# A change to a kernel

A Trainium2 kernel in raw Bass. Each change is traced through the code before it is run; then its result is given, and at the end why.

## The inputs

From the reference program:

~~~python
kernel_name = 'mk_adj_preln_d4_adj_256_df95b5'
~~~

The reference program's inputs, by name, type and shape:

~~~text
x: float32 [16, 1024, 256]
adj: int32 [16, 1024, 1024]
L0_gnn_Wq: float32 [256, 256]
L0_gnn_bq: float32 [256]
L0_gnn_Wk: float32 [256, 256]
L0_gnn_bk: float32 [256]
L0_gnn_Wv: float32 [256, 256]
L0_gnn_bv: float32 [256]
L0_gnn_Wo: float32 [256, 256]
L0_gnn_bo: float32 [256]
L1_gnn_W_msg: float32 [256, 256]
L1_gnn_W_upd: float32 [256, 256]
L1_gnn_bias: float32 [256]
L2_gnn_W: float32 [256, 256]
L2_gnn_a1: float32 [32]
L2_gnn_a2: float32 [32]
L2_gnn_edge_emb: float32 [50, 8]
L2_gnn_ln_gamma: float32 [256]
L2_gnn_ln_beta: float32 [256]
L3_gnn_W: float32 [256, 256]
L3_gnn_a: float32 [512, 1]
~~~

## The kernel

This version passes the check below. Parts that the changes do not touch are left out, as marked.

~~~python
from contextlib import ExitStack
import numpy as np
import concourse.bass as bass
from concourse import mybir
class Steps:
    def __init__(self, engine, semaphore):
        self.engine, self.semaphore, self.count = engine, semaphore, 0
    def did(self, instruction):
        instruction.then_inc(self.semaphore, 1)
        self.count += 1
        return self.count
    def after(self, count):
        self.engine.wait_ge(self.semaphore, count)
def build_program(nc, x_dram, adj_dram, w, out_dram):
    f32, f16, bf16, i32 = mybir.dt.float32, mybir.dt.float16, mybir.dt.bfloat16, mybir.dt.int32
    ALU, ACT, AX = mybir.AluOpType, mybir.ActivationFunctionType, mybir.AxisListType
    B, N, D = x_dram.shape
    P = 128
    NT = N // P
    DT = D // P
    H = 8
    HD = D // H
    HG = 4
    NG = H // HG
    NH = N // 512
# ... lines 26 to 31 left out
    STEP = 2.0 ** 60
# ... lines 33 to 35 left out
    EARLY = 4
# ... lines 37 to 39 left out
    SINGLES = 2
    PAIRS = (NT - SINGLES) // 2
    OPS = SINGLES + PAIRS
    ctx = ExitStack()
    with ctx:
        def sb(name, shape, dt):
            return ctx.enter_context(nc.sbuf_tensor(name, shape, dt))
# ... lines 47 to 49 left out
        hT = sb("hT", [P, DT, N], f32)
        adjN = sb("adjN", [P, NT, N], f16)
        adjT = sb("adjT", [P, NT, N], f16)
        maskN = sb("maskN", [P, NT, N], bf16)
        headpairs = sb("headpairs", [P, 8192], f32)
# ... lines 55 to 57 left out
        zbuf = sb("zbuf", [P, 3, N], f32)
        pbuf = sb("pbuf", [P, 3, N], f32)
        pairs16 = headpairs[:, :].bitcast(f16)
        QP = pairs16[:, 0:H * N].rearrange("p (h n) -> p h n", h=H)
        KP = pairs16[:, H * N:2 * H * N].rearrange("p (h n) -> p h n", h=H)
        MHW = 258
# ... lines 64 to 70 stand in the diff
        chosen = wide[:, :].bitcast(f16).rearrange("p (b t n) -> p b t n", b=2, t=NT)
        step = zbuf[:, :, :].bitcast(bf16).rearrange("p b (q n) -> p b q n", q=2)
        s1_rows = qkparts[0:2 * H, 0:N]
        bigV, smallV = x_next, V
        partH, partL = (m[:, :, :].bitcast(f16).rearrange("p t n -> p (t n)")[:, 0:NT * H * 2 * HW]
# ... lines 76 to 85 left out
        bv_b, bo_b, b1_b, gam_b, bet_b = (sb(n, [P, D], f32) for n in
                                          ("bv_b", "bo_b", "b1_b", "gam_b", "bet_b"))
        bq_c, bk_c = sb("bq_c", [P, DT], f32), sb("bk_c", [P, DT], f32)
        a2_b = sb("a2_b", [P, 2, HD], f32)
        edge_b = sb("edge_b", [P, H], f32)
        both = sb("both", [P, H], f32)
# ... lines 92 to 103 stand in the diff
        bcS = sb("bcS", [P, 2, P], f32)
        deg = sb("deg", [P, NT, 2], f32)
        gmax = sb("gmax", [P, 2 + NH], f32)
# ... lines 107 to 119 left out
        bank = [pair[i // 2][:, (i % 2) * 512:(i % 2) * 512 + 512] for i in range(8)]
# ... lines 121 to 123 left out
        with nc.Block() as block:
            @block.sync
            def _(sp):
                for name, dst in (("L0_gnn_Wq", wq), ("L0_gnn_Wk", wk), ("L0_gnn_Wv", wv),
                                  ("L0_gnn_Wo", wo), ("L1_gnn_W_msg", wmsg), ("L1_gnn_W_upd", wupd),
                                  ("L2_gnn_W", w2), ("L3_gnn_W", w3)):
                    sp.dma_start(dst[:, :, :], w[name].rearrange("(t p) n -> p t n", p=P)).then_inc(w_in, 16)
                sp.wait_ge(w_in, 8 * 16)
            @block.scalar
            def _(act):
# ... lines 134 to 149 left out
            def _(pool):
                nc.gpsimd.memset(nhalf[:, :], -0.5)
                nc.gpsimd.memset(two_c[:, :], 2.0)
                nc.gpsimd.memset(identF[:, :], 0.0).then_inc(ident_set, 1)
                nc.gpsimd.memset(identH[:, :], 0.0).then_inc(ident_set, 1)
# ... lines 155 to 160 left out
            def _(dve):
# ... lines 162 to 164 left out
                nc.vector.tensor_scalar(bq_c[:, :], bq_c[:, :], QSCALE, None, ALU.mult)
                nc.vector.tensor_scalar(bet_b[:, :], bet_b[:, :], -2.0, None, ALU.add)
                nc.vector.tensor_scalar(wq[:, :, :].rearrange("p t d -> p (t d)"),
# ... lines 168 to 173 stand in the diff
                            pbuf[:, c, k * D:(k + 1) * D].rearrange("p (h d) -> p h d", h=H),
                            w2[:, c, :].rearrange("p (h d) -> p h d", h=H),
                            a2_b[:, k, :].unsqueeze(1).to_broadcast([P, H, HD]), ALU.mult))
                        n = steps.did(nc.vector.tensor_tensor(
                            pbuf[:, c, (2 + k) * D:(3 + k) * D],
                            w3[:, c, :], zbuf[:, 0, k * D:(k + 1) * D], ALU.mult))
                steps.after(n)
                for c in range(DT):
                    for k in range(2):
                        nc.vector.tensor_reduce(wa2[:, c, k, :],
                                                pbuf[:, c, k * D:(k + 1) * D].rearrange("p (h d) -> p h d", h=H),
                                                AX.X, ALU.add)
# ... lines 186 to 192 stand in the diff
                 "msg_psum", "msg_hi", "msg_parts", "ones_set", "agg_psum", "upd_psum",
                 "s_rows", "s_cols", "wh_psum", "gmax_ready", "gmax_spread", "theta_ready", "t2_ready", "s1_row", "s1_out",
                 "exp_ready", "lifted", "small_ready", "big_ready", "small_hi", "big_hi", "den_hi", "den_lo",
                 "small_lo", "big_lo",
                 "share_psum", "share_copied", "step_ready", "m_ready", "m_used", "head_psum", "head_read",
                 "hout_ready", "shift0_ready", "shift3_ready", "shift4_ready", "z4_ready", "gamma_done", "y_ready", "y_exp",
                 "a3_psum", "f3_cols", "wh3_psum", "f3_ready", "a3_ready", "e3_ready", "b3_ready",
                 "wh3_copied", "flat_ready", "max_ready", "pu_ready", "g3_ready", "out3_psum", "o_exp",
                 "x_done0", "x_done1", "x_done2", "x_done3", "dve_steps", "out_written"]
        names += [f"adj_in{t}" for t in range(NT)] + [f"{of}_pairs{h}" for of in ("query", "key") for h in range(H)]
        names += [f"s1_in{h}" for h in range(H)]
        for L in range(5):
# ... lines 205 to 211 stand in the diff
            "pv_done": GROUPS, "rden_ready": GROUPS, "sums_spread": GROUPS, "sums_copied": GROUPS, "ctx_ready": GROUPS,
            "projected": NT, "x_done0": NT, "x_done1": NT, "x_done2": NT // 2, "x_done3": NT // 2,
            "masked": NT, "biased": 1, "adjT_psum": NT, "adjT_ready": NT,
            "msg_psum": NT // 2, "msg_hi": NT // 2, "msg_parts": NT // 2, "ones_set": 1, "agg_psum": NT, "upd_psum": NT,
            "s_rows": NH, "s_cols": 1, "wh_psum": NT // 2, "gmax_ready": 1, "gmax_spread": 1, "theta_ready": 1,
            "t2_ready": 1, "s1_row": NH, "exp_ready": 3, "lifted": 1, "small_ready": NT // 2, "big_ready": NT // 2,
# ... lines 218 to 228 left out
        for L in range(5):
            PER_BATCH.update({f"ln_var{L}": NT // 2, f"ln_rstd{L}": NT // 2, f"ln_x{L}": NT, f"ln_psum{L}": NT // 2,
                              f"hT_ready{L}": NT // 2})
        def at(name, b, count):
            return b * PER_BATCH[name] + count
        def unit(u):
# ... lines 235 to 254 stand in the diff
            for t in (2 * k, 2 * k + 1):
                n = steps.did(nc.vector.bn_aggr(meanvar[:, t, :], stats[:, t, :]))
            steps.after(n)
            nc.vector.tensor_scalar(vareps[:, 2 * k:2 * k + 2], meanvar[:, 2 * k:2 * k + 2, 1], EPS, None, ALU.add)\
                .then_inc(S[f"ln_var{L}"], 1)
        def norm_apply(dve, b, L, k, nodes):
            dve.wait_ge(S[f"ln_rstd{L}"], at(f"ln_rstd{L}", b, k + 1))
            for t in (2 * k, 2 * k + 1):
# ... lines 263 to 278 stand in the diff
        def norm_roots(pool, b, L):
            for k in range(NT // 2):
                norm_root(pool, b, L, k)
        def ln_pair(pe, b, L, k, to):
            for t in (2 * k, 2 * k + 1):
# ... lines 284 to 327 stand in the diff
            stack(sp, QP, (QH, QH, QL, QL), 0, S["query_pairs0"])
            sp.wait_ge(S["k_parts"], at("k_parts", b, NH))
            stack(sp, KP, (KH, KL, KH, KL), 0, S["key_pairs0"])
            for h in range(1, HG):
                stack(sp, QP, (QH, QH, QL, QL), h, S[f"query_pairs{h}"])
                stack(sp, KP, (KH, KL, KH, KL), h, S[f"key_pairs{h}"])
        def add_bias(pool, b):
# ... lines 335 to 337 left out
            nc.gpsimd.tensor_tensor(x_next[:, :, :], x_next[:, :, :],
                                    bo_b[:, :].unsqueeze(1).to_broadcast([P, NT, D]), ALU.add).then_inc(S["biased"], 1)
# ... lines 340 to 353 stand in the diff
                    sp.wait_ge(S["agg_psum"], at("agg_psum", b, NT))
                    for h in range(H):
                        sp.dma_start(s1_all[:, h, :], s1_dram[h, :].partition_broadcast(P))\
# ... lines 357 to 363 stand in the diff
                    for k in range(NT // 2):
                        sp.wait_ge(S["x_done3"], at("x_done3", b, k + 1))
                        sp.dma_start(out_r[:, 2 * k:2 * k + 2, :], x[:, 2 * k:2 * k + 2, :])\
                            .then_inc(S["out_written"], 16)
                sp.wait_ge(S["out_written"], at("out_written", B, 0))
            @block.gpsimd
            def _(pool):
                load_adjacency(pool, 0)
                norm_roots(pool, 0, 0)
# ... lines 373 to 379 stand in the diff
                        nc.gpsimd.tensor_tensor(xn[:, two, :], xn[:, two, :],
                                                bet_b[:, :].unsqueeze(1).to_broadcast([P, 2, D]), ALU.add)\
                            .then_inc(S["y_ready"], 1)
                    for k in range(NT // 2 + 2):
                        if k < NT // 2:
                            norm_root(pool, b, 4, k)
                        if k >= 2:
# ... lines 387 to 395 stand in the diff
            @block.scalar
            def _(act):
# ... lines 398 to 406 stand in the diff
                        act.wait_ge(S["z_ready"], at("z_ready", b, u + 1))
                        if u >= 3:
                            act.wait_ge(S["turned"], at("turned", b, 2 * (u - 3) + 2))
                        nc.scalar.activation(pbuf[:, u % 3, :], zbuf[:, u % 3, :], ACT.Exp, bias=nmax[:, u:u + 1],
                                             scale=-1.0, accum_out=den[:, HG * g + r:HG * g + r + 1])\
# ... lines 412 to 440 left out
                    for a in range(NT):
                        if a in (NT - 3, NT - 1):
                            hT_pair(act, b, 2, (a - NT + 3) // 2, 4 + (a - NT + 3) // 2)
                        if a == 0:
                            for h in range(H):
                                act.wait_ge(S[f"query_pairs{h}"], at(f"query_pairs{h}", b, 4 * 16))
                                act.wait_ge(S[f"key_pairs{h}"], at(f"key_pairs{h}", b, 4 * 16))
# ... lines 448 to 450 left out
                    def copy_rows(nh):
                        act.wait_ge(S["s_rows"], at("s_rows", b, nh + 1))
# ... lines 453 to 462 left out
                    def high(done, whole_part, at, k):
                        two = slice(2 * k, 2 * k + 2)
                        nc.scalar.activation(partH[:, two, :, at:at + HD],
                                             whole_part[:, two, :].rearrange("p t (h d) -> p t h d", h=H), ACT.Copy)\
                            .then_inc(done, 1)
# ... lines 468 to 470 left out
                    nc.scalar.activation(partH[:, :, :, HW + HD], v2[:, :, :], ACT.Copy).then_inc(S["den_hi"], 1)
                    act.wait_ge(S["lifted"], at("lifted", b, 1))
                    nc.scalar.activation(partH[:, :, :, HD], b2[:, 1, :, :], ACT.Copy).then_inc(S["den_hi"], 1)
# ... lines 474 to 481 left out
                    for g in range(H * PAIRS):
# ... lines 483 to 487 left out
                        if g >= 3:
                            done = g - 3
                            act.wait_ge(S["m_ready"], at("m_ready", b, done // PAIRS * OPS + SINGLES + done % PAIRS + 1))
                        for q in range(2):
                            last = nc.scalar.activation(step[:, g % 3, q, :], s1_all[:, h, :], ACT.Relu,
                                                        bias=theta[:, 1, j + q, h:h + 1], scale=STEP)
# ... lines 494 to 496 left out
                    def standardise(k):
                        act.wait_ge(S["shift4_ready"], at("shift4_ready", b, k + 1))
# ... lines 499 to 509 stand in the diff
                            .then_inc(S["y_exp"], 1)
                    for k in range(NT // 2 + 1):
                        if k < NT // 2:
# ... lines 513 to 521 stand in the diff
                    nc.scalar.activation(zbuf[:, 0, :], pair[0][:, :], ACT.Exp, bias=f3[:, 1:2])\
                        .then_inc(S["a3_ready"], 1)
# ... lines 524 to 534 left out
                    for k in range(NT // 2):
                        if k < 3:
                            flat(k)
# ... lines 538 to 554 stand in the diff
                            .then_inc(S["o_exp"], 1)
# ... lines 556 to 570 stand in the diff
                        for t in (2 * k, 2 * k + 1):
# ... lines 572 to 580 stand in the diff
                    def late_half(p, half):
                        if half == 0 and p < 6:
                            pe.wait_ge(S["v_ready"], at("v_ready", b, p - 1))
                        elif half == 0:
                            pe.wait_ge(S["q_parts"], at("q_parts", b, NH + p - 5))
                        last = query_key_half(p, half)
                        if half == 1:
                            last.then_inc(S["qk_psum"], 1)
                    def scores(u):
                        g, r = unit(u)
                        h, it = g // NT * HG + r, g % NT
                        if it == 0:
                            pe.wait_ge(S[f"query_pairs{h}"], at(f"query_pairs{h}", b, 4 * 16))
                            pe.wait_ge(S[f"key_pairs{h}"], at(f"key_pairs{h}", b, 4 * 16))
# ... lines 595 to 602 left out
                    def turn(u):
                        pe.wait_ge(S["p_ready"], at("p_ready", b, u + 1))
                        for half in range(2):
                            if u >= 1:
                                pe.wait_ge(S["pt_odd" if half else "pt_even"], at("pt_odd" if half else "pt_even", b, u))
# ... lines 608 to 612 left out
                    def weigh_values(g, quarter):
                        hg = g // NT
                        if quarter == 0:
                            pe.wait_ge(S["pt_even"], at("pt_even", b, units_until(g)))
                            pe.wait_ge(S["pt_odd"], at("pt_odd", b, units_until(g)))
                            if g < 2:
                                pe.wait_ge(S["k_parts"], at("k_parts", b, NH + g + 1))
                            else:
                                pe.wait_ge(S["ctx_ready"], at("ctx_ready", b, g - 1))
                            if g >= NT + 2:
                                pe.wait_ge(S["x_done0"], at("x_done0", b, g - NT - 1))
# ... lines 624 to 637 left out
                    def project_out(g):
                        it = g - NT
# ... lines 640 to 649 left out
                    for u in range(UNITS + 13):
                        if u == 2:
                            pe.wait_ge(S["v_ready"], at("v_ready", b, 2))
                        if u == 9:
                            pe.wait_ge(S["v_ready"], at("v_ready", b, NT // 2))
# ... lines 655 to 681 left out
                    for j in range(NT):
# ... lines 683 to 694 left out
                        project(bank[2 + j % 2][:, 0:D], 1, j, wupd).then_inc(S["upd_psum"], 1)
# ... lines 696 to 707 left out
                    def turn_scores(nh):
                        pe.wait_ge(S["s1_row"], at("s1_row", b, nh + 1))
# ... lines 710 to 742 left out
                    pe.wait_ge(S["s1_row"], at("s1_row", b, NH))
# ... lines 744 to 761 left out
                    for h in range(H - 1):
                        if h < 4:
                            pe.wait_ge(S["share_copied"], at("share_copied", b, 2 * h + 2))
                        else:
                            pe.wait_ge(S["head_read"], at("head_read", b, h // 2 - 1))
                        for j in range(NT):
                            if j < SINGLES:
                                pe.wait_ge(S["m_ready"], at("m_ready", b, h * OPS + j + 1))
                            elif (j - SINGLES) % 2 == 0:
                                pe.wait_ge(S["m_ready"], at("m_ready", b, h * OPS + SINGLES + (j - SINGLES) // 2 + 1))
                            for t in range(NT):
                                last = pick(h, j, t)
                            last.then_inc(S["m_used"], 1)
# ... lines 775 to 780 stand in the diff
                        for j in range(NT):
# ... lines 782 to 788 stand in the diff
                        last.then_inc(S["a3_psum"], 1)
                    def second_cols(t):
                        for c in range(DT):
                            last = nc.tensor.matmul(bank[2][:, t:t + 1], hT[:, c, t * P:(t + 1) * P],
                                                    wa3[:, c, 1:2], start=(c == 0), stop=(c == DT - 1))
                        return last
# ... lines 795 to 800 stand in the diff
                    pe.wait_ge(S["hT_ready3"], at("hT_ready3", b, 2))
                    first_rows(0)
                    ln_pair(pe, b, 3, 3, 7)
# ... lines 804 to 814 left out
                    for j in range(NT):
                        pe.wait_ge(S["g3_ready"], at("g3_ready", b, j + 1))
                        for i in range(NT):
                            last = nc.tensor.matmul(pair[i // 4][:, (i % 4) * D:(i % 4 + 1) * D], PU[:, j, i * P:(i + 1) * P],
                                                    V[:, j, :], start=(j == 0 and i % 2 == 0), stop=(j == NT - 1),
# ... lines 820 to 831 stand in the diff
                dve.wait_ge(S["x_in"], 16)
                for k in range(NT // 2):
                    norm_stats(dve, 0, steps, 0, k, x_next)
                for k in range(NT // 2):
# ... lines 836 to 843 stand in the diff
                    n = steps.did(nc.vector.scalar_tensor_tensor(xh, zbuf[:, k // 2, (k % 2) * 512:(k % 2 + 1) * 512],
                                                                 1.0, xh, ALU.min, ALU.add))
                    steps.after(n)
                    nc.vector.scalar_tensor_tensor(xh, bank[k], 0.0, xh, ALU.max, ALU.add).then_inc(S["x_done3"], 1)
                for b in range(B):
                    def values(k):
                        dve.wait_ge(S["v_psum"], at("v_psum", b, k + 1))
                        nc.vector.tensor_tensor(V[:, 2 * k:2 * k + 2, :], bank[4 + k].rearrange("p (t d) -> p t d", t=2),
                                                bv_b[:, :].unsqueeze(1).to_broadcast([P, 2, D]), ALU.add)\
# ... lines 853 to 858 stand in the diff
                        nc.vector.tensor_tensor_reduce(out=zbuf[:, u % 3, :], in0=pair[u % 2][:, :], in1=maskN[:, it, :],
                                                       scale=-1.0, scalar=3e38, op0=ALU.add, op1=ALU.min,
                                                       accum_out=nmax[:, u:u + 1]).then_inc(S["z_ready"], 1)
                    def turned_even(u):
                        g, r = unit(u)
# ... lines 864 to 868 left out
                    def inverse_sums(g):
                        dve.wait_ge(S["p_ready"], at("p_ready", b, units_until(g)))
                        nc.vector.reciprocal(rden[:, HG * g:HG * g + HG], den[:, HG * g:HG * g + HG]).then_inc(S["rden_ready"], 1)
                    def context(g):
                        hg, it = g // NT, g % NT
                        dve.wait_ge(S["sums_copied"], at("sums_copied", b, g + 1))
                        if g == 0:
                            dve.wait_ge(S["qk_psum"], at("qk_psum", b, 2 * DT * NH))
                        nc.vector.tensor_tensor(hT[:, hg, it * P:(it + 1) * P], bank[6 + g % 2][:, 0:P], bcS[:, g % 2, :],
                                                ALU.mult).then_inc(S["ctx_ready"], 1)
                    def residual0(it):
                        if it == 0:
                            dve.wait_ge(S["biased"], at("biased", b, 1))
                            dve.wait_ge(S["out_written"], at("out_written", b, 0))
                        dve.wait_ge(S["projected"], at("projected", b, it + 1))
                        nc.vector.tensor_tensor(x[:, it, :], bank[6 + it % 2][:, 256:256 + D], x_next[:, it, :], ALU.add)\
                            .then_inc(S["x_done0"], 1)
                        dve.wait_ge(S["x_done0"], at("x_done0", b, it + 1))
# ... lines 887 to 889 left out
                    for u in range(UNITS + 13):
# ... lines 891 to 906 left out
                        if u >= 15 and (u - 15) % HG == 0 and (u - 15) // HG >= NT:
                            it = (u - 15) // HG - NT
# ... lines 909 to 911 left out
                    nc.vector.memset(msgH[:, :, D:D + 1], 1.0).then_inc(S["ones_set"], 1)
                    for k in range(NT // 2):
                        dve.wait_ge(S["msg_hi"], at("msg_hi", b, k + 1))
                        nc.vector.tensor_tensor(msgL[:, 2 * k:2 * k + 2, :], bank[4 + k].rearrange("p (t d) -> p t d", t=2),
                                                msgH[:, 2 * k:2 * k + 2, 0:D], ALU.subtract).then_inc(S["msg_parts"], 1)
                    for j in range(NT):
# ... lines 918 to 931 left out
                        if j % 2 == 1:
# ... lines 933 to 938 stand in the diff
                        n = steps.did(nc.vector.reduce_max(gmax[0:2 * H, 2 + nh:3 + nh],
                                                           pair[0][0:2 * H, nh * 512:(nh + 1) * 512], AX.X))
                    steps.after(n)
                    n = steps.did(nc.vector.reduce_max(gmax[0:2 * H, 0:1], gmax[0:2 * H, 2:2 + NH], AX.X))
# ... lines 943 to 975 left out
                    def weigh(done, to, by, k):
                        two = slice(2 * k, 2 * k + 2)
                        nc.vector.tensor_tensor(to[:, two, :].rearrange("p t (h d) -> p (t h) d", h=H),
                                                bank[4 + k].rearrange("p (h d) -> p h d", h=2 * H),
                                                by[:, two, :].rearrange("p t h -> p (t h)").unsqueeze(2)
                                                .to_broadcast([P, 2 * H, HD]), ALU.mult).then_inc(done, 1)
                    def low(done, whole_part, at, k):
                        two = slice(2 * k, 2 * k + 2)
                        nc.vector.tensor_tensor(partL[:, two, :, at:at + HD],
                                                whole_part[:, two, :].rearrange("p t (h d) -> p t h d", h=H),
                                                partH[:, two, :, at:at + HD], ALU.subtract).then_inc(done, 1)
# ... lines 987 to 1004 left out
                    def choose_one(h, j):
# ... lines 1006 to 1009 left out
                        nc.vector.scalar_tensor_tensor(chosen[:, h % 2, j, :], s1_all[:, h, :], theta[:, 0, j, h:h + 1],
                                                       adjT[:, j, :], ALU.is_gt, ALU.mult).then_inc(S["m_ready"], 1)
                    def choose_two(h, q):
# ... lines 1013 to 1016 left out
                        nc.vector.tensor_tensor(chosen[:, h % 2, j:j + 2, :], step[:, g % 3, :, :], adjT[:, j:j + 2, :],
                                                ALU.min).then_inc(S["m_ready"], 1)
                    def gather_two(g):
# ... lines 1020 to 1024 left out
                        else:
                            dve.wait_ge(S["head_read"], at("head_read", b, g))
# ... lines 1027 to 1031 left out
                        nc.vector.tensor_tensor(share[:, :, hs, :], share[:, :, hs, :], risen[:, :, :, :], ALU.add)\
                            .then_inc(S["head_read"], 1)
                    def gather(h, half, ts):
# ... lines 1035 to 1037 left out
                        else:
                            dve.wait_ge(S["head_psum"], at("head_psum", b, half + 1))
                        dve.wait_ge(S["head_read"], at("head_read", b, H // 2 - 1 if h < H - 1 else H // 2 + half))
# ... lines 1041 to 1046 left out
                        nc.vector.tensor_tensor(share[:, ts, h, :], share[:, ts, h, :], risen[:, ts, 0, :], ALU.add)\
                            .then_inc(S["head_read"], 1)
# ... lines 1049 to 1056 left out
                    def finish_half(half):
                        ts = slice(half * 4, half * 4 + 4)
                        gather(H - 1, half, ts)
                        dve.wait_ge(S["head_read"], at("head_read", b, H // 2 + 1 + half))
# ... lines 1061 to 1098 left out
                    for k in range(1, HALVES + 2):
                        if k < HALVES:
                            residual2(k)
                        if 2 <= k < HALVES + 2:
# ... lines 1103 to 1114 stand in the diff
                    steps.after(n)
                    n = steps.did(nc.vector.reduce_max(f3[:, 0:1], f3[:, 3:3 + NH], AX.X))
                    steps.after(n)
                    n = steps.did(nc.vector.tensor_scalar(f3[:, 1:2], f3[:, 0:1], -1.0, None, ALU.mult))
                    nc.vector.tensor_scalar(f3[:, 2:3], f3[:, 0:1], -SLOPE, None, ALU.mult).then_inc(S["f3_ready"], 1)
# ... lines 1120 to 1126 left out
                    for j in range(NT):
                        dve.wait_ge(S["flat_ready"], at("flat_ready", b, j + 1))
                        nc.vector.scalar_tensor_tensor(PU[:, j, :], zbuf[:, 0, :], b3[:, j:j + 1], pbuf[:, j % 3, :],
                                                       ALU.mult, ALU.max).then_inc(S["max_ready"], 1)
# ... lines 1131 to 1137 left out
                        dve.wait_ge(S["wh3_copied"], at("wh3_copied", b, j // 2 + 1))
                        nc.vector.tensor_scalar(V[:, j, :], V[:, j, :], rden3[:, j:j + 1], None, ALU.mult)\
                            .then_inc(S["g3_ready"], 1)
                        if b + 1 < B and j >= 1:
# ... lines 1142 to 1149 stand in the diff
_WEIGHTS = ["L0_gnn_Wq", "L0_gnn_bq", "L0_gnn_Wk", "L0_gnn_bk", "L0_gnn_Wv", "L0_gnn_bv", "L0_gnn_Wo", "L0_gnn_bo",
            "L1_gnn_W_msg", "L1_gnn_W_upd", "L1_gnn_bias", "L2_gnn_W", "L2_gnn_a1", "L2_gnn_a2", "L2_gnn_edge_emb",
# ... lines 1152 to 1165 left out
~~~

## The check

Each version is built for the chip and then run in the instruction-level simulator with its race detector on. The run must end, and the outputs must be finite and agree with the reference within bounds. A version can fail by a data race, a semaphore race, a deadlock, NaN or inf, wrong values, a read of memory that it has not written, or a refusal by the build. The simulator fills memory that was never written with NaN and refuses most reads of bytes that still belong to an earlier tile.

## Change 1, to the kernel above

~~~diff
--- before.py
+++ after.py
@@ -64,7 +64,10 @@
         msgH = pairs16[:, 0:NT * MHW].rearrange("p (t d) -> p t d", t=NT)
         msgL = pairs16[:, NT * MHW:NT * MHW + NT * D].rearrange("p (t d) -> p t d", t=NT)
         s1_all = headpairs[:, :].rearrange("p (h n) -> p h n", h=H)
-        QH, QL, KH, KL = (adjT[:, k * DT:(k + 1) * DT, :] for k in range(4))
+        front_parts = pairs16[:, HG * N:H * N].rearrange("p (k n) -> p k n", k=4)
+        QH, QL, KH, KL = ((front_parts[:, k, :], adjT[:, k, :]) for k in range(4))
+        xn0 = headpairs[:, 0:NT * D].rearrange("p (t d) -> p t d", t=NT)
+        hT0 = headpairs[:, 3 * NT * D:4 * NT * D].rearrange("p (c n) -> p c n", c=DT)
         xn = qkparts[:, 0:NT * D].rearrange("p (t d) -> p t d", t=NT)
         x_next = qkparts[:, NT * D:2 * NT * D].rearrange("p (t d) -> p t d", t=NT)
         PT = wide[:, :].rearrange("p (b r t n) -> p b r t n", b=2, r=HG, t=NT)
@@ -92,12 +95,15 @@
         two_c = sb("two_c", [P, 1], f32)
         identF = sb("identF", [P, P], f32)
         identH = sb("identH", [P, P], f16)
+        minusH = sb("minusH", [P, P], f16)
         nhalf = sb("nhalf", [P, NT], f32)
         stats = sb("stats", [P, NT, 6], f32)
         meanvar = sb("meanvar", [P, NT, 2], f32)
         vareps = sb("vareps", [P, NT], f32)
         rstd = sb("rstd", [P, NT], f32)
         shifts = sb("shifts", [P, NT], f32)
+        meanvar0 = sb("meanvar0", [P, NT, 2], f32)
+        vareps0, rstd0, shifts0 = (sb(n, [P, NT], f32) for n in ("vareps0", "rstd0", "shifts0"))
         nmax = sb("nmax", [P, UNITS], f32)
         den = sb("den", [P, UNITS], f32)
         rden = sb("rden", [P, UNITS], f32)
@@ -168,6 +174,7 @@
                                         wq[:, :, :].rearrange("p t d -> p (t d)"), QSCALE, None, ALU.mult)
                 dve.wait_ge(ident_set, 4)
                 nc.vector.tensor_tensor(both[:, :], identF[:, 0:H], identF[:, H:2 * H], ALU.add)
+                nc.vector.tensor_scalar(minusH[:, :], identH[:, :], -1.0, None, ALU.mult)
                 for c in range(DT):
                     for k in range(2):
                         n = steps.did(nc.vector.tensor_tensor(
@@ -186,7 +193,7 @@
                         n = steps.did(nc.vector.tensor_reduce(wa3[:, c, k:k + 1],
                                                               pbuf[:, c, (2 + k) * D:(3 + k) * D], AX.X, ALU.add))
                 steps.after(n)
-        names = ["x_in", "q_parts", "k_parts", "v_ready", "qk_psum", "v_psum", "qk_high",
+        names = ["x_in", "x_seen", "qk_rest", "q_parts", "k_parts", "v_ready", "qk_psum", "v_psum", "qk_high",
                  "scores", "z_ready", "p_ready", "turned", "pt_even", "pt_odd", "pv_done", "rden_ready",
                  "sums_spread", "sums_copied", "ctx_ready", "projected",
                  "masked", "biased", "adjT_psum", "adjT_ready",
@@ -205,7 +212,7 @@
             names += [f"ln_var{L}", f"ln_rstd{L}", f"ln_x{L}", f"ln_psum{L}", f"hT_ready{L}"]
         S = {n: sem(n) for n in names}
         PER_BATCH = {
-            "x_in": 16, "s1_out": 16, "out_written": NT // 2 * 16,
+            "x_in": 16, "x_seen": 16, "qk_rest": EARLY, "s1_out": 16, "out_written": NT // 2 * 16,
             "q_parts": DT * NH, "k_parts": DT * NH, "qk_high": 2 * DT * NH, "qk_psum": 2 * DT * NH,
             "v_psum": NT // 2, "v_ready": NT // 2,
             "scores": UNITS, "z_ready": UNITS, "p_ready": UNITS, "turned": 2 * UNITS, "pt_even": UNITS, "pt_odd": UNITS,
@@ -235,20 +242,23 @@
             return (u % 2, u // 2) if u < 2 * HG else (u // HG, u % HG)
         def units_until(g):
             return 2 * HG - 1 if g == 0 else HG * (g + 1)
-        def load_nodes(sp, index):
-            sp.dma_start(x_next[:, :, :], x_dram[index].rearrange("(t p) d -> p t d", p=P)).then_inc(S["x_in"], 16)
+        def load_nodes(sp, index, done):
+            sp.dma_start(x_next[:, :, :], x_dram[index].rearrange("(t p) d -> p t d", p=P)).then_inc(done, 16)
         def load_adjacency(pool, index):
             for t in range(NT):
                 pool.dma_start(adjN[:, t, :], adj_dram[index, t * P:(t + 1) * P, :]).then_inc(S[f"adj_in{t}"], 16)
         def stack(engine, to, quarters, h, done):
             rows = slice(h % HG * HD, (h % HG + 1) * HD)
             for k, part in enumerate(quarters):
-                engine.dma_start(to[k * HD:(k + 1) * HD, h, :], part[rows, h // HG, :]).then_inc(done, 16)
+                engine.dma_start(to[k * HD:(k + 1) * HD, h, :], part[h // HG][rows, :]).then_inc(done, 16)
         def make_mask(dve, b, t):
             dve.wait_ge(S[f"adj_in{t}"], at(f"adj_in{t}", b, 16))
             nc.vector.tensor_scalar(maskN[:, t, :], adjN[:, t, :], 0.0, MASKED, ALU.is_equal, ALU.mult)\
                 .then_inc(S["masked"], 1)
+        def moments(L):
+            return (meanvar, vareps, rstd, shifts) if L else (meanvar0, vareps0, rstd0, shifts0)
         def norm_stats(dve, b, steps, L, k, nodes):
+            meanvar, vareps, _, _ = moments(L)
             for t in (2 * k, 2 * k + 1):
                 n = steps.did(nc.vector.bn_stats(stats[:, t, :], nodes[:, t, :]))
             steps.after(n)
@@ -263,16 +273,19 @@
                 nc.vector.tensor_scalar(xn[:, t, :], nodes[:, t, :], meanvar[:, t, 0:1], rstd[:, t:t + 1],
                                         ALU.subtract, ALU.mult).then_inc(S[f"ln_x{L}"], 1)
         def shift(dve, b, L, k):
+            meanvar, _, rstd, shifts = moments(L)
             two = slice(2 * k, 2 * k + 2)
             dve.wait_ge(S[f"ln_rstd{L}"], at(f"ln_rstd{L}", b, k + 1))
             nc.vector.scalar_tensor_tensor(shifts[:, two], meanvar[:, two, 0], -1.0, rstd[:, two],
                                            ALU.mult, ALU.mult).then_inc(S[f"shift{L}_ready"], 1)
         def normalise(act, b, L, k, nodes):
+            _, _, rstd, shifts = moments(L)
             act.wait_ge(S[f"shift{L}_ready"], at(f"shift{L}_ready", b, k + 1))
             for t in (2 * k, 2 * k + 1):
-                nc.scalar.activation(xn[:, t, :], nodes[:, t, :], ACT.Identity, bias=shifts[:, t:t + 1],
+                nc.scalar.activation((xn if L else xn0)[:, t, :], nodes[:, t, :], ACT.Identity, bias=shifts[:, t:t + 1],
                                      scale=rstd[:, t:t + 1]).then_inc(S[f"ln_x{L}"], 1)
         def norm_root(pool, b, L, k):
+            _, vareps, rstd, _ = moments(L)
             pool.wait_ge(S[f"ln_var{L}"], at(f"ln_var{L}", b, k + 1))
             nc.gpsimd.tensor_tensor(rstd[:, 2 * k:2 * k + 2], vareps[:, 2 * k:2 * k + 2], nhalf[:, 0:2], ALU.pow)\
                 .then_inc(S[f"ln_rstd{L}"], 1)
@@ -284,44 +297,55 @@
                 pe.wait_ge(S[f"ln_x{L}"], at(f"ln_x{L}", b, t + 1))
                 for c in range(DT):
                     last = nc.tensor.transpose(bank[to][:, c * 256 + (t % 2) * P:c * 256 + (t % 2 + 1) * P],
-                                               xn[:, t, c * P:(c + 1) * P], identF[:, :])
+                                               (xn if L else xn0)[:, t, c * P:(c + 1) * P], identF[:, :])
             last.then_inc(S[f"ln_psum{L}"], 1)
         def hT_pair(act, b, L, k, of):
             act.wait_ge(S[f"ln_psum{L}"], at(f"ln_psum{L}", b, k + 1))
-            nc.scalar.activation(hT[:, :, 2 * k * P:(2 * k + 2) * P], bank[of].rearrange("p (c n) -> p c n", c=DT),
+            nc.scalar.activation((hT if L else hT0)[:, :, 2 * k * P:(2 * k + 2) * P],
+                                 bank[of].rearrange("p (c n) -> p c n", c=DT),
                                  ACT.Relu).then_inc(S[f"hT_ready{L}"], 1)
         def query_key_half(p, half):
             c, isk, nh = p // 4, (p // 2) % 2, p % 2
             columns = slice(half * 256, half * 256 + 256)
             for k in range(DT):
                 last = nc.tensor.matmul(chunk_bank(p)[:, columns], (wk if isk else wq)[:, k, c * P:(c + 1) * P],
-                                        hT[:, k, nh * 512 + half * 256:nh * 512 + half * 256 + 256],
+                                        hT0[:, k, nh * 512 + half * 256:nh * 512 + half * 256 + 256],
                                         start=(k == 0 and half == 0), stop=(k == DT - 1), skip_group_check=True)
             return last
         def query_key_chunk(p):
             c, isk, nh = p // 4, (p // 2) % 2, p % 2
             for k in range(DT):
                 last = nc.tensor.matmul(chunk_bank(p), (wk if isk else wq)[:, k, c * P:(c + 1) * P],
-                                        hT[:, k, nh * 512:(nh + 1) * 512], start=(k == 0), stop=(k == DT - 1))
+                                        hT0[:, k, nh * 512:(nh + 1) * 512], start=(k == 0), stop=(k == DT - 1))
             return last
         def chunk_bank(p):
-            return bank[4 + p] if p < 4 else bank[6 + p % 2]
+            return bank[p] if p < EARLY else bank[6 + p % 2]
         def early_chunk(pe, b, p):
             pe.wait_ge(S["hT_ready0"], at("hT_ready0", b, 2 if p == 0 else NT // 2))
             query_key_chunk(p).then_inc(S["qk_psum"], 1)
         def high_part(act, b, p):
             c, isk, nh = p // 4, (p // 2) % 2, p % 2
             act.wait_ge(S["qk_psum"], at("qk_psum", b, p + 1))
-            if b > 0 and p == 0:
+            if b > 0 and p == EARLY:
                 act.wait_ge(S["pu_ready"], at("pu_ready", b - 1, NT))
-            nc.scalar.activation((KH if isk else QH)[:, c, nh * 512:(nh + 1) * 512], chunk_bank(p), ACT.Identity,
+            nc.scalar.activation((KH if isk else QH)[c][:, nh * 512:(nh + 1) * 512], chunk_bank(p), ACT.Identity,
                                  bias=(bk_c if isk else bq_c)[:, c:c + 1]).then_inc(S["qk_high"], 1)
+        def less_high(pe, b, p):
+            isk, nh = (p // 2) % 2, p % 2
+            pe.wait_ge(S["qk_high"], at("qk_high", b, p + 1))
+            nc.tensor.matmul(chunk_bank(p), minusH[:, :], (KH if isk else QH)[0][:, nh * 512:(nh + 1) * 512],
+                             start=False, stop=True, skip_group_check=True).then_inc(S["qk_rest"], 1)
+        def rest_part(act, b, p):
+            isk, nh = (p // 2) % 2, p % 2
+            act.wait_ge(S["qk_rest"], at("qk_rest", b, p + 1))
+            nc.scalar.activation((KL if isk else QL)[0][:, nh * 512:(nh + 1) * 512], chunk_bank(p), ACT.Identity,
+                                 bias=(bk_c if isk else bq_c)[:, 0:1]).then_inc(S["k_parts" if isk else "q_parts"], 1)
         def low_part(dve, b, p):
             c, isk, nh = p // 4, (p // 2) % 2, p % 2
             hi, lo, bias = (KH, KL, bk_c) if isk else (QH, QL, bq_c)
             n5 = slice(nh * 512, (nh + 1) * 512)
             dve.wait_ge(S["qk_high"], at("qk_high", b, p + 1))
-            nc.vector.scalar_tensor_tensor(lo[:, c, n5], chunk_bank(p), bias[:, c:c + 1], hi[:, c, n5],
+            nc.vector.scalar_tensor_tensor(lo[c][:, n5], chunk_bank(p), bias[:, c:c + 1], hi[c][:, n5],
                                            ALU.add, ALU.subtract).then_inc(S["k_parts" if isk else "q_parts"], 1)
         def stacks_front(sp, b):
             sp.wait_ge(S["q_parts"], at("q_parts", b, NH))
@@ -340,14 +364,21 @@
         with nc.Block() as block:
             @block.sync
             def _(sp):
-                load_nodes(sp, 0)
+                load_nodes(sp, 0, S["x_in"])
                 stacks_front(sp, 0)
                 for b in range(B):
                     sp.wait_ge(S["q_parts"], at("q_parts", b, DT * NH))
                     sp.wait_ge(S["k_parts"], at("k_parts", b, DT * NH))
+                    sp.wait_ge(S["v_psum"], at("v_psum", b, NT // 2))
+                    for h in range(HG):
+                        sp.wait_ge(S[f"query_pairs{h}"], at(f"query_pairs{h}", b, 4 * 16))
+                        sp.wait_ge(S[f"key_pairs{h}"], at(f"key_pairs{h}", b, 4 * 16))
                     for h in range(HG, H):
                         stack(sp, QP, (QH, QH, QL, QL), h, S[f"query_pairs{h}"])
                         stack(sp, KP, (KH, KL, KH, KL), h, S[f"key_pairs{h}"])
+                    if b + 1 < B:
+                        sp.wait_ge(S["x_done0"], at("x_done0", b, NT))
+                        load_nodes(sp, b + 1, S["x_seen"])
                     sp.wait_ge(S["s1_row"], at("s1_row", b, NH))
                     sp.dma_start(s1_dram[:, :], s1_rows[0:H, :]).then_inc(S["s1_out"], 16)
                     sp.wait_ge(S["s1_out"], at("s1_out", b, 16))
@@ -357,7 +388,7 @@
                             .then_inc(S[f"s1_in{h}"], 16)
                     if b + 1 < B:
                         sp.wait_ge(S["big_lo"], at("big_lo", b, NT // 2))
-                        load_nodes(sp, b + 1)
+                        load_nodes(sp, b + 1, S["x_in"])
                         sp.wait_ge(S["m_ready"], at("m_ready", b, H * OPS))
                         stacks_front(sp, b + 1)
                     out_r = out_dram[b].rearrange("(t p) d -> p t d", p=P)
@@ -373,7 +404,10 @@
                 add_bias(pool, 0)
                 for b in range(B):
                     norm_roots(pool, b, 1)
-                    norm_roots(pool, b, 2)
+                    for k in range(NT // 2):
+                        if b + 1 < B:
+                            norm_root(pool, b + 1, 0, k)
+                        norm_root(pool, b, 2, k)
                     def plus_beta(k):
                         two = slice(2 * k, 2 * k + 2)
                         pool.wait_ge(S["gamma_done"], at("gamma_done", b, k + 1))
@@ -387,9 +421,6 @@
                             plus_beta(k - 2)
                     norm_roots(pool, b, 3)
                     if b + 1 < B:
-                        pool.wait_ge(S["ln_x3"], at("ln_x3", b, NT))
-                        norm_roots(pool, b + 1, 0)
-                    if b + 1 < B:
                         pool.wait_ge(S["head_psum"], at("head_psum", b, 2))
                         load_adjacency(pool, b + 1)
                         add_bias(pool, b + 1)
@@ -398,9 +429,11 @@
                 for k in range(NT // 2):
                     normalise(act, 0, 0, k, x_next)
                 for k in range(NT // 2):
-                    hT_pair(act, 0, 0, k, 4 + k)
+                    hT_pair(act, 0, 0, k, k)
                 for p in range(EARLY):
                     high_part(act, 0, p)
+                for p in range(EARLY):
+                    rest_part(act, 0, p)
                 for b in range(B):
                     def exp_unit(u):
                         g, r = unit(u)
@@ -499,11 +532,27 @@
                         for t in (2 * k, 2 * k + 1):
                             nc.scalar.activation(xn[:, t, :], xn[:, t, :], ACT.Identity, bias=shifts[:, t:t + 1],
                                                  scale=rstd[:, t:t + 1]).then_inc(S["z4_ready"], 1)
+                    if b + 1 < B:
+                        act.wait_ge(S["x_in"], at("x_in", b + 1, 16))
+                        for k in range(NT // 2):
+                            normalise(act, b + 1, 0, k, x_next)
+                        act.wait_ge(S["m_ready"], at("m_ready", b, H * OPS))
+                        for k in range(NT // 2):
+                            hT_pair(act, b + 1, 0, k, k)
                     standardise(0)
+                    if b + 1 < B:
+                        high_part(act, b + 1, 0)
                     standardise(1)
+                    if b + 1 < B:
+                        high_part(act, b + 1, 1)
                     for k in range(NT // 2):
                         if k + 2 < NT // 2:
                             standardise(k + 2)
+                        if b + 1 < B and k < 2:
+                            high_part(act, b + 1, 2 + k)
+                        elif b + 1 < B:
+                            rest_part(act, b + 1, 2 * k - 4)
+                            rest_part(act, b + 1, 2 * k - 3)
                         act.wait_ge(S["y_ready"], at("y_ready", b, k + 1))
                         nc.scalar.activation(zbuf[:, k // 2, (k % 2) * 2 * D:(k % 2 + 1) * 2 * D],
                                              xn[:, 2 * k:2 * k + 2, :].rearrange("p t d -> p (t d)"), ACT.Exp, bias=two_c[:, :])\
@@ -513,9 +562,6 @@
                             normalise(act, b, 3, k, x)
                         if k >= 1:
                             hT_pair(act, b, 3, k - 1, 4 + k - 1)
-                    if b + 1 < B:
-                        for k in range(2):
-                            normalise(act, b + 1, 0, k, x_next)
                     act.wait_ge(S["f3_ready"], at("f3_ready", b, 1))
                     nc.scalar.activation(zbuf[:, 1, :], pair[0][:, :], ACT.Exp, bias=f3[:, 2:3], scale=SLOPE)\
                         .then_inc(S["a3_ready"], 1)
@@ -538,17 +584,8 @@
                         act.wait_ge(S["wh3_psum"], at("wh3_psum", b, k + 1))
                         nc.scalar.activation(V[:, 2 * k:2 * k + 2, :].rearrange("p t d -> p (t d)"), bank[4 + k], ACT.Copy)\
                             .then_inc(S["wh3_copied"], 1)
-                        if b + 1 < B and k < 2:
-                            normalise(act, b + 1, 0, 2 + k, x_next)
                     for j in range(3, NT):
                         flat(j)
-                        if b + 1 < B:
-                            if j in (4, 5):
-                                for k in (2 * j - 8, 2 * j - 7):
-                                    hT_pair(act, b + 1, 0, k, 4 + k)
-                    if b + 1 < B:
-                        for p in range(EARLY):
-                            high_part(act, b + 1, p)
                     for k in range(NT // 2):
                         act.wait_ge(S["out3_psum"], at("out3_psum", b, k + 1))
                         nc.scalar.activation(zbuf[:, k // 2, (k % 2) * 512:(k % 2 + 1) * 512], bank[k], ACT.Exp)\
@@ -556,15 +593,18 @@
             @block.tensor
             def _(pe):
                 for k in range(NT // 2):
-                    ln_pair(pe, 0, 0, k, 4 + k)
+                    ln_pair(pe, 0, 0, k, k)
+                pe.wait_ge(S["hT_ready0"], at("hT_ready0", 0, NT // 2))
                 for p in range(EARLY):
                     early_chunk(pe, 0, p)
+                for p in range(EARLY):
+                    less_high(pe, 0, p)
                 for b in range(B):
                     def project(out, L, t, weights):
                         if L > 0:
                             pe.wait_ge(S[f"hT_ready{L}"], at(f"hT_ready{L}", b, t // 2 + 1))
                         for c in range(DT):
-                            last = nc.tensor.matmul(out, hT[:, c, t * P:(t + 1) * P], weights[:, c, :],
+                            last = nc.tensor.matmul(out, (hT if L else hT0)[:, c, t * P:(t + 1) * P], weights[:, c, :],
                                                     start=(c == 0), stop=(c == DT - 1))
                         return last
                     def project_pair(L, k, weights, done):
@@ -572,9 +612,6 @@
                             last = project(bank[4 + k][:, (t % 2) * D:(t % 2 + 1) * D], L, t, weights)
                         last.then_inc(done, 1)
                     def values_half(k, half):
-                        if half == 0:
-                            part = "k_parts" if k >= 2 else "q_parts"
-                            pe.wait_ge(S[part], at(part, b, k % 2 + 1))
                         last = project(bank[4 + k][:, half * D:(half + 1) * D], 0, 2 * k + half, wv)
                         if half == 1:
                             last.then_inc(S["v_psum"], 1)
@@ -775,6 +812,10 @@
                         if h == 0:
                             for t in range(NT // 2, NT):
                                 shares(t)
+                    if b + 1 < B:
+                        pe.wait_ge(S["head_read"], at("head_read", b, H // 2 - 1))
+                        for k in range(NT // 2):
+                            ln_pair(pe, b + 1, 0, k, k)
                     pe.wait_ge(S["head_read"], at("head_read", b, H // 2 - 2))
                     pe.wait_ge(S["m_ready"], at("m_ready", b, H * OPS))
                     for t in range(NT):
@@ -782,7 +823,15 @@
                             last = pick(H - 1, j, t)
                         if t % 4 == 3:
                             last.then_inc(S["head_psum"], 1)
+                    if b + 1 < B:
+                        pe.wait_ge(S["hT_ready0"], at("hT_ready0", b + 1, NT // 2))
+                        for p in range(EARLY):
+                            early_chunk(pe, b + 1, p)
+                        for p in range(EARLY):
+                            less_high(pe, b + 1, p)
                     def first_rows(nh):
+                        if b + 1 < B:
+                            pe.wait_ge(S["q_parts"], at("q_parts", b + 1, NH))
                         for c in range(DT):
                             last = nc.tensor.matmul(pair[0][:, nh * 512:(nh + 1) * 512], wa3[:, c, 0:1].to_broadcast([P, P]),
                                                     hT[:, c, nh * 512:(nh + 1) * 512], start=(c == 0), stop=(c == DT - 1))
@@ -795,6 +844,8 @@
                     ln_pair(pe, b, 3, 0, 4)
                     ln_pair(pe, b, 3, 1, 5)
                     pe.wait_ge(S["hT_ready3"], at("hT_ready3", b, 1))
+                    if b + 1 < B:
+                        pe.wait_ge(S["k_parts"], at("k_parts", b + 1, NH))
                     second_cols(0)
                     second_cols(1)
                     ln_pair(pe, b, 3, 2, 6)
@@ -820,12 +871,6 @@
                                                     skip_group_check=True)
                             if j == NT - 1 and i % 2 == 1:
                                 last.then_inc(S["out3_psum"], 1)
-                        if b + 1 < B and j < 2:
-                            for k in (2 * j, 2 * j + 1):
-                                pe.wait_ge(S["wh3_copied"], at("wh3_copied", b, k + 1))
-                                ln_pair(pe, b + 1, 0, k, 4 + k)
-                        elif b + 1 < B and j < 2 + EARLY:
-                            early_chunk(pe, b + 1, j - 2)
             @block.vector
             def _(dve):
                 steps = Steps(dve, S["dve_steps"])
@@ -836,8 +881,6 @@
                     shift(dve, 0, 0, k)
                 for t in range(NT):
                     make_mask(dve, 0, t)
-                for p in range(EARLY):
-                    low_part(dve, 0, p)
                 def residual3(b, k):
                     xh = x[:, 2 * k:2 * k + 2, :].rearrange("p t d -> p (t d)")
                     dve.wait_ge(S["o_exp"], at("o_exp", b, k + 1))
@@ -853,6 +896,8 @@
                             .then_inc(S["v_ready"], 1)
                     def mask_and_max(u):
                         it = unit(u)[0] % NT
+                        if u < 2 or (unit(u)[0] < NT and unit(u)[1] == 0):
+                            dve.wait_ge(S["masked"], at("masked", b, it + 1))
                         dve.wait_ge(S["scores"], at("scores", b, u + 1))
                         if u >= 3:
                             dve.wait_ge(S["p_ready"], at("p_ready", b, u - 2))
@@ -933,6 +978,12 @@
                             norm_stats(dve, b, steps, 2, j // 2, x)
                         elif j >= 2:
                             norm_apply(dve, b, 2, j // 2 - 1, x)
+                        if b + 1 < B and j % 2 == 0:
+                            if j == 0:
+                                dve.wait_ge(S["x_seen"], at("x_seen", b, 16))
+                            norm_stats(dve, b + 1, steps, 0, j // 2, x_next)
+                        elif b + 1 < B:
+                            shift(dve, b + 1, 0, j // 2)
                     norm_apply(dve, b, 2, NT // 2 - 1, x)
                     for nh in range(NH):
                         dve.wait_ge(S["s1_row"], at("s1_row", b, nh + 1))
@@ -1103,12 +1154,6 @@
                             shift(dve, b, 3, k - 2)
                         if 1 <= k < HALVES + 1:
                             next_stats(k - 1)
-                    if b + 1 < B:
-                        dve.wait_ge(S["x_in"], at("x_in", b + 1, 16))
-                        for k in range(NT // 2):
-                            norm_stats(dve, b + 1, steps, 0, k, x_next)
-                        for k in range(NT // 2):
-                            shift(dve, b + 1, 0, k)
                     for nh in range(NH):
                         dve.wait_ge(S["a3_psum"], at("a3_psum", b, nh + 1))
                         n = steps.did(nc.vector.reduce_max(f3[:, 3 + nh:4 + nh], pair[0][:, nh * 512:(nh + 1) * 512], AX.X))
@@ -1142,8 +1187,6 @@
                             make_mask(dve, b + 1, j - 1)
                     if b + 1 < B:
                         make_mask(dve, b + 1, NT - 1)
-                        for p in range(EARLY):
-                            low_part(dve, b + 1, p)
                     dve.wait_ge(S["ln_x3"], at("ln_x3", b, NT))
                     for k in range(NT // 2):
                         residual3(b, k)
~~~

### Trace

1. Hunks, in order.
 - Aliases: QH, QL, KH, KL become tuples (c=0 in `front_parts`, c=1 in adjT rows 0..3). `xn0` and `hT0` are placed in headpairs.
 - SBUF and semaphores: `minusH`, `meanvar0`, `vareps0`, `rstd0`, `shifts0`, `x_seen`, `qk_rest`.
 - `moments(L)` picks the buffers; norm and transpose helpers use xn0/hT0 for L=0.
 - Early chunks move from banks 4..7 to 0..3. `less_high` and `rest_part` replace `low_part` for p<4.
 - SP: more waits before stacks of heads 4..7, and an extra x load.
 - Pool, ACT, PE and DVE: layer-0 work of b+1 moves earlier. `values_half` loses waits, `mask_and_max` gains one.

2. Map of headpairs in f32 columns, with N=1024, D=256, NT=8, H=8, DT=2 (the `EARLY`, bank and view arithmetic fits these). xn0 is 0..2047 (QP heads 0..3, s1_all heads 0,1). front_parts is f16 4096..8191, thus f32 2048..4095 (QP heads 4..7, s1_all 2,3). KP heads 0..3 are 4096..6143. hT0 is 6144..8191 (KP heads 4..7, s1_all 6,7). The four views are disjoint.

3. Do the front stacks overwrite something live? They write QP heads 0..3 over xn0 after `q_parts` reaches NH=2. That follows all four ln_pair transposes, since early chunks wait hT_ready0 = 4. KP heads 0..3 touch nothing live in batch 0. In b+1, `m_ready` = H*OPS = 40 precedes them, so s1_all heads 4,5 are finished.

4. Stacks of heads 4..7 overwrite front_parts and hT0. Readers of front_parts are the front DMAs, and SP now waits `query_pairs{h}` and `key_pairs{h}` at 64 for h=0..3. Readers of hT0 are the eight chunks (q_parts and k_parts = 4) and the value matmuls (`v_psum` = 4). All readers are covered. PE reaches the values without needing heads 4..7, so this gives no cycle.

5. Numbers of the split: bank = q; high = f16(q+b). `less_high` adds minusH.T @ high = -high with start=False, on bits the chunk set; `rest_part` adds the bias, giving q+b-high. The Trainium skill's PSUM page says a matmul without first_mm adds where has_written is set, and an ACT read does not change the bits. The f16 operands match in dtype and output is 512 fp32, one bank. minusH is written after `dve.wait_ge(ident_set, 4)` in the setup block, before this block's PE reads.

6. Could PE write a bank while ACT reads it? less_high(p) waits qk_high p+1; rest_part waits qk_rest p+1. early_chunk overwrites banks that hT_pair reads, and the inserted `hT_ready0` = 4 wait precedes p=0. Ordered.

7. q_parts now has two incrementers: ACT for p=0,1 and DVE for p=4,5. Can DVE's third arrive before ACT's second? low_part(4) waits qk_high 5, which ACT increments in high_part(4), behind the rest_parts in its queue. The memory page calls the ScalarE queue strict FIFO, so 1,2 precede 3,4.

8. x_next, b to b+1: SP waits x_done0 = 8, past residual0's reads, then loads with x_seen. DVE at j=0 waits x_seen = 16(b+1), runs the stats, and only later writes bigV. The second load waits big_lo, and ACT waits `x_in` at (b+1,16) before normalising. One load per semaphore is in flight. Any further alias of the upper half of qkparts in left-out lines is unseen.

9. DVE/Pool interleave: j=0 gives ln_var0 to 1; j=1 stats layer 2 k=0 and shift(0). Pool does root(b+1,0,0), then root(b,2,0). j=2 norm_apply(2,0) finds its root. At j=7, shift(3) needs root(b+1,0,3), whose variance came at j=6; root(b,2,2) ahead of it needs stats from j=5. No cycle. `stats` is shared, but each norm_stats waits on steps after bn_aggr. The separate moments keep layers 2, 4 and 3 from overwriting values needed by normalise.

10. ACT writes xn0 for b+1 over s1_all heads 0,1. Its last Relu unit is g=23, done=20, waiting m_ready 6*5+2+2+1 = 35, so heads 0 and 1 are long chosen. hT0 covers heads 6,7, and `m_ready` = 40 stands before hT_pair; the same wait covers front_parts.

11. PE transposes into banks 0..3 for b+1. Head waits (h=4,5 on head_read 1; h=6 on 2) fit pairs of banks reused every four heads; heads 4,5 leave pair 0,1 at head_read 3, the new wait `H // 2 - 1` = 3. Heads 6,7 fit banks 4..7. The line of pick is left out; this reading rests on the wait counts.

12. Cycle test there: PE stops for ln_x0(b+1) before head 7. ACT needs the Relu loop complete, which needs m_ready up to 35 and no head-7 matmul. Head-7 masks reuse slot 1, last used by head 5, already issued. PE then picks head 7, and waits hT_ready0, needing m_ready 40: satisfiable. ACT standardise(0) needs head_psum, given before that wait. high 0..3 finish by k=1; rest 0..3 run at k=2,3; less_high feeds them. first_rows waits q_parts, second_cols waits k_parts (bank 2 holds p=2). All progress.

13. Values lost their waits. Chunks p<4 no longer use banks 4..7, so batch 0 is clear. For b>0, banks 4..7 were last read by wh3 copies; PE waited every g3_ready, and DVE issued those after wh3_copied. V is rewritten only after v_psum, queued behind the output matmuls.

14. Removed low_part used to imply masks before scores. The new masked wait covers u=0,1 (tiles 0,1), u=8 (group 2, r=0), then each new tile through group 7; later groups reuse them.

15. adjT: high_part(p=4) waits pu_ready(b-1,8), now first to write adjT. low_part follows by qk_high. Closed.

16. scores(b+1,0) against residual3's reads of banks 0..3: before the change low_part already preceded residual3, so query_pairs never covered it; the deciding lines are left out and not altered. Likewise, project_out must read hT and not call `project` with L=0; its body is left out.

17. New SBUF is 256+64+96 = 416 bytes per partition; the total cannot be formed.

18. Riskiest access: hT0 and xn0 inside headpairs for b+1, closed by `act.wait_ge(S["m_ready"], at("m_ready", b, H * OPS))` and SP's v_psum wait. No printed line yields a fault, so a pass is forecast, with doubt over the unseen body of project_out and hidden aliases.

Verdict before the run: it passes the check (chance of passing: 77 in 100).

### Result

The version passed the check. It also gave the right result on a Trainium2 chip.

## Why change 1 passed

A near version failed with a data race:

~~~text
RaceCondition: Single-core race (core 0)
READ(maskN) without proper synchronization with prior op WRITE(maskN) which is DVE instruction #46, but this READ is only synchronized with DVE instructions through #45.
Prior Instruction I-68455 : DVE TensorScalarPtr wait:S[adj_in0]>=16 out=[dt.bfloat16@maskN_set:[[8192, 128], [1, 1024]]] in=[dt.float16@adjN_set:[[8192, 128], [1, 1024]], 0, -1000000000000000000000000000000] op0=AluOpType.is_equal reverse0=False op1=AluOpType.mult reverse1=False apply_transpose=False is_tensor_scalar_addr=False is_scalar_tensor_tensor=False is_tensor_tensor_scan=False negate_second_output=False  update:S[masked]++1
[cut]
~~~

From that version to this one:

~~~diff
--- before.py
+++ after.py
@@ -897,4 +897,6 @@
                     def mask_and_max(u):
                         it = unit(u)[0] % NT
+                        if u < 2 or (unit(u)[0] < NT and unit(u)[1] == 0):
+                            dve.wait_ge(S["masked"], at("masked", b, it + 1))
                         dve.wait_ge(S["scores"], at("scores", b, u + 1))
                         if u >= 3:
~~~

The change removed the DVE `low_part` calls for p < `EARLY`. They stood behind `make_mask` on DVE and incremented `q_parts` and `k_parts`. So the chain from the stacks through `query_pairs`, the PE scores and `scores` also told DVE that its mask writes had finished. Now ACT's `rest_part` gives those increments, and the chain no longer passes through the masks.

The near version's message shows the gap: a READ of maskN is synchronized with DVE only through #45, while #46 is the write with `wait:S[adj_in0]>=16` and `update:S[masked]++1`, tile 0 of batch 0. The reader is likely `mask_and_max(0)`, whose `in1=maskN[:, it, :]` takes that tile. The Trainium skill's VectorE page also says that the DRAIN after every DVE op does not make a same-engine read after write safe.

The added `dve.wait_ge(S["masked"], at("masked", b, it + 1))` closes it. It fires at u = 0, 1, 8, 12, 16, 20, 24 and 28, the first use of each of the eight tiles.

The other large risk, xn0, hT0 and front_parts inside headpairs, is held by two sets of waits. For hT0 and front_parts it is ACT's wait for `m_ready` = 40 per batch. ACT writes xn0 before that wait, and there the `m_ready` waits of its Relu loop, up to 35, cover heads 0 and 1. The stacks over these views are held by SP's waits on q_parts, k_parts, v_psum and the front pairs.

The trace in hindsight. The forecast was right. Step 14 decided it: it saw that the removed `low_part` had carried the mask order, and listed the new waits correctly. Step 4 is false in "Readers of front_parts are the front DMAs": `less_high` also reads `(KH if isk else QH)[0]`. That read is covered, because `rest_part` waits for `qk_rest` before it increments q_parts or k_parts. Step 18 is false for xn0: ACT runs `normalise(act, b + 1, 0, k, x_next)` before the `m_ready` = 40 wait, so that wait does not close the xn0 write; the 35 of step 10 does. The other numbers recount, 35, 40 and 416 bytes among them.

Steps 8, 11 and 16 leaned on left-out lines: aliases of qkparts, the banks of `pick`, the scores banks, and the body of `project_out`. The pass settles these for the check, and the separate chip run gave the right result. The space total of step 17 is settled by the build.

To carry over. When work that increments a semaphore moves from one engine to another, list what earlier writes on the old engine that chain also ordered, same-engine reads included, and find a wait for each first read.
